# A change to a kernel

A Trainium2 kernel in raw Bass. Each change is traced through the code before it is run; then its result is given, and at the end why.

## The inputs

From the reference program:

~~~python
kernel_name = 'mk_adaln_ffn_d2_seqx_r8_b1fe20'
~~~

The reference program's inputs, by name, type and shape:

~~~text
x: float32 [8, 128, 512]
itok_B_3_7: int32 [8]
itok_B_1_7: int32 [8]
L0_cond_weight: float32 [8, 512, 512]
L0_ffn_weight: float32 [512, 512]
L0_ffn_bias: float32 [512]
L0_ffn_lora_A: float32 [3, 16, 512]
L0_ffn_lora_B: float32 [3, 512, 16]
L0_ffn_lora_start_indices: int32 [4]
L1_cond_weight: float32 [512, 512]
L1_cond_bias: float32 [512]
L1_cond_lora_a_weights: float32 [8, 16, 512]
L1_cond_lora_b_weights: float32 [8, 512, 16]
L1_cond_scaling_factors: float32 [8]
L1_ffn_W: float32 [512, 512]
L1_ffn_b: float32 [512]
L1_ffn_A: float32 [512, 32]
L1_ffn_Bmat: float32 [32, 512]
L1_ffn_LiMEs: float32 [8, 32]
~~~

## The kernel

This version passes the check below. Parts that the changes do not touch are left out, as marked.

~~~python
from contextlib import ExitStack
import concourse.bass as bass
from concourse import mybir
F32 = mybir.dt.float32
F32R = mybir.dt.float32r
I32 = mybir.dt.int32
ALU = mybir.AluOpType
ACT = mybir.ActivationFunctionType
AX = mybir.AxisListType
P = 128
EPS = 1e-6
GAMMA = 0.5
SOFT_TOPK_TEMP = 0.5
ALPHA = 16.0
NB, S, D = 8, 128, 512
C = D // P
NP = NB // 2
NL0, R0 = 3, 16
NL1, R1 = 8, 16
K0, K1 = NL0 * R0, NL1 * R1
R, NE = 32, 8
NS = R + 2 * NE
SCALING = ALPHA / R
EARLY = {"small": C * NS, "b1": C * K1, "b2c": C, "s": 1, "b3": 1}
AL = {"a_t": C * P, "l_t": NE}
MIDDLE = {"bias": D, "a0": C * K0, "b0": D, "b1c": C}
# ... lines 27 to 30 left out
    at = 0
# ... lines 32 to 35 left out
def build(nc, id0, ids, x, W0, W1, W23, early, al, middle, late, out):
    NW = W0.shape[0]
    ctx = ExitStack()
    with ctx:
        def sb(name, shape, dt=F32):
            return ctx.enter_context(nc.sbuf_tensor(name, shape, dt))
        def sem(name):
            return ctx.enter_context(nc.semaphore(name))
        RING = 3
        w_in = sb("w_in", [P, RING, C * D])
        w_hi = sb("w_hi", [P, 2, C, D], F32R)
        w_lo = sb("w_lo", [P, 2, C, D], F32R)
        w1_hi = sb("w1_hi", [P, C, D], F32R)
        w1_lo = sb("w1_lo", [P, C, D], F32R)
        m_hi = sb("m_hi", [P, C, D], F32R)
        m_lo = sb("m_lo", [P, C, D], F32R)
        x_in = sb("x_in", [P, NP, C, 2 * S])
        x_hi = sb("x_hi", [P, NP, C, 2 * S], F32R)
        x_lo = sb("x_lo", [P, NP, C, 2 * S], F32R)
        c0_row = sb("c0_row", [P, 2, D])
        c0_hi = sb("c0_hi", [P, 2, C, 2 * S], F32R)
        c0_lo = sb("c0_lo", [P, 2, C, 2 * S], F32R)
# ... lines 58 to 61 left out
        a0_t = sb("a0_t", [P, C, 2 * K0], F32R)
        b0_hi = sb("b0_hi", [2 * K0, D], F32R)
# ... lines 64 to 66 left out
        be_hi = sb("be_hi", [K1, D], F32R)
        be_lo = sb("be_lo", [K1, D], F32R)
        ae = sb("ae", [P, C, 2 * NS], F32R)
        bes = sb("bes", [K1, 2 * NS], F32R)
        bm_parts = sb("bm_parts", [P, D], F32R)
        l_diag = sb("l_diag", [NB * NE, NB, R])
        early_t = sb("early_t", [P, width(EARLY)])
        middle_t = sb("middle_t", [P, width(MIDDLE)])
# ... lines 75 to 83 stand in the diff
        group_f = sb("group_f", [P, 3])
        ids_f = sb("ids_f", [P, NB + NL0 + 1])
# ... lines 86 to 92 left out
        r2d = sb("r2d", [2, 2])
# ... lines 94 to 104 left out
        small = early_t[:, place(EARLY, "small")].rearrange("p (c n) -> p c n", n=NS)
        b1_t = early_t[:, place(EARLY, "b1")].rearrange("p (c k) -> p c k", k=K1)
        b2_c = early_t[:, place(EARLY, "b2c")]
        s_c = early_t[:, place(EARLY, "s")]
        b3_c = early_t[:, place(EARLY, "b3")]
        bias_all = middle_t[:, place(MIDDLE, "bias")]
        a0_f = middle_t[:, place(MIDDLE, "a0")].rearrange("p (c k) -> p c k", k=K0)
        b0_f = middle_t[0:2 * K0, place(MIDDLE, "b0")]
# ... lines 113 to 115 left out
        l_rep = late_t[0:NB * NE, place(LATE, "lr")]
        x3 = x_in[:, NP - 1].rearrange("p c s -> p (c s)")
        be_f, bes_f = x3[:, 0:D], x3[:, D:D + NS]
        ae_f = x3[:, D + NS:D + NS + C * NS].rearrange("p (c n) -> p c n", n=NS)
        x2 = x_in[:, NP - 2].rearrange("p c s -> p (c s)")
        al_t = x2[0:R, 0:width(AL)]
# ... lines 122 to 127 stand in the diff
        free = [w_in[:, n] for n in range(RING)]
        z_t = free[0][0:2 * NS, 0:NB * S]
        zr = free[0][:, NB * S:NB * (S + NS)].rearrange("p (b n) -> p b n", n=NS)
        zp = free[0][:, NB * (S + NS):NB * (S + NS + R)].rearrange("p (b r) -> p b r", r=R)
        w_tok = free[0][0:NB * NE, NB * (S + NS + R):NB * (S + NS + R) + S]
        zs = free[1][:, 0:NB * P].rearrange("p (b g r) -> p b g r", b=NB, g=4)
        z_parts = c0_hi[:, 0].rearrange("p c s -> p (c s)").rearrange("p (b s) -> p b s", b=NB)
# ... lines 135 to 146 stand in the diff
        a0_hi_done, a0_done = sem("a0_hi_done"), sem("a0_done")
        b0_hi_done, b0_done = sem("b0_hi_done"), sem("b0_done")
# ... lines 149 to 158 stand in the diff
        low0_ready, low0_hi_done, low0_lo_done = sem("low0_ready"), sem("low0_hi_done"), sem("low0_lo_done")
        low1_ready, low1_hi_done, low1_lo_done = sem("low1_ready"), sem("low1_hi_done"), sem("low1_lo_done")
        y_ready, x1_summed = sem("y_ready"), sem("x1_summed")
        x1_hi_done, x1_lo_done = sem("x1_hi_done"), sem("x1_lo_done")
        al_ready, small_done = sem("al_ready"), sem("small_done")
        small_hi_done, small_lo_done = sem("small_hi_done"), sem("small_lo_done")
        bias_ready, be_ready, smalls_ready = sem("bias_ready"), sem("be_ready"), sem("smalls_ready")
        bias_done, be_scaled, be_done, ae_saved = sem("bias_done"), sem("be_scaled"), sem("be_done"), sem("ae_saved")
        ae_ready, aet_ready, aet_saved = sem("ae_ready"), sem("aet_ready"), sem("aet_saved")
        ae_summed, ae_done, bsm_step = sem("ae_summed"), sem("ae_done"), sem("bsm_step")
        bes_saved, bes_summed, bes_done = sem("bes_saved"), sem("bes_summed"), sem("bes_done")
# ... lines 170 to 173 left out
        rb_ready, lg_step, sub_done, ex_done = sem("rb_ready"), sem("lg_step"), sem("sub_done"), sem("ex_done")
# ... lines 175 to 183 left out
        def columns(step):
            return slice(0, D) if step < NB - 1 else slice(D // 2 * (step - NB + 1), D // 2 * (step - NB + 2))
        def f32(ap):
            return ap.bitcast(F32)
        def w23_in(c, which):
            at = 2 * D * (c % 2) + D * which
            return w_in[:, c // 2, at:at + D]
# ... lines 191 to 262 stand in the diff
                sp.dma_start(out[b][:, at], out_sb[:, b % 4, at]).then_inc(out_stored[b % 4], 16)
            for n in range(4):
# ... lines 265 to 303 stand in the diff
                                    channel_multiplier=1).then_inc(ldiag_step, 1)
            pool.wait_ge(ldiag_step, 1)
# ... lines 306 to 337 stand in the diff
                nc.scalar.copy(m_hi[:, m], bank[m][:]).then_inc(m_hi_done, 1)
            def low0_high(i):
# ... lines 340 to 343 left out
                for j in range(2):
                    at = slice(S * j, S * (j + 1))
                    last = nc.scalar.activation(low0_hi[:, at], bank[6][0:2 * K0, at], ACT.Copy,
                                                scale=mask0[0:2 * K0, 2 * i + j:2 * i + j + 1])
                last.then_inc(low0_hi_done, 1)
            def low1_high(i):
                act.wait_ge(low1_ready, i + 1)
                for j in range(2):
                    b = 2 * i + j
                    last = nc.scalar.activation(low1_hi[:, b], bank[7][:, S * j:S * (j + 1)], ACT.Copy,
# ... lines 354 to 359 stand in the diff
                    act.wait_ge(c0t_ready, b - 1)
                act.wait_ge(c0_ready, b + 1)
                nc.scalar.copy(c0_row[:, b % 2], bank[b % 2][:]).then_inc(c0_saved, 1)
            def c0_high(b):
                if b >= 4:
                    act.wait_ge(y_ready, 2 * (b // 2 - 1))
                act.wait_ge(c0t_ready, b + 1)
                nc.scalar.copy(tok(c0_hi[:, (b // 2) % 2], b),
                               bank[2 + b % 2][:].rearrange("p (c s) -> p c s", s=S)).then_inc(c0t_hi_done, 1)
# ... lines 369 to 410 stand in the diff
            nc.scalar.copy(bes[:, 0:NS], bes_f).then_inc(bes_saved, 1)
            act.wait_ge(ae_summed, 1)
            nc.scalar.copy(ae[:, :, 0:NS], ae_f).then_inc(ae_saved, 1)
            nc.scalar.copy(bm_parts[:], bm4).then_inc(bm_hi_done, 1)
            for i in range(1, NP):
# ... lines 416 to 440 left out
            nc.scalar.activation(gate[:], gate[:], ACT.Exp, scale=-1.0 / SOFT_TOPK_TEMP).then_inc(gate_exp, 1)
            act.wait_ge(zp_hi_done, 1)
            hi2 = f32(zp_hi[:]).unsqueeze(2).to_broadcast([P, NB, 2, R])
            nc.scalar.copy(zs[:, :, 0:2, :], hi2).then_inc(zs_hi_done, 1)
            act.wait_ge(zst_ready, 1)
            nc.scalar.copy(z_parts[:, 0:4], bank[4][:].rearrange("p (b s) -> p b s", s=S)).then_inc(zst_saved, 1)
            act.wait_ge(zst_ready, 2)
# ... lines 448 to 461 stand in the diff
                dve.wait_ge(c0t_hi_done, b + 1)
                nc.vector.tensor_tensor(tok(c0_lo[:, (b // 2) % 2], b),
                                        bank[2 + b % 2][:].rearrange("p (c s) -> p c s", s=S),
                                        f32(tok(c0_hi[:, (b // 2) % 2], b)), ALU.subtract).then_inc(c0t_lo_done, 1)
            def low0_low(i):
# ... lines 467 to 469 left out
                for j in range(2):
                    at = slice(S * j, S * (j + 1))
                    last = nc.vector.scalar_tensor_tensor(low0_lo[:, at], bank[6][0:2 * K0, at],
                                                          mask0[0:2 * K0, 2 * i + j:2 * i + j + 1],
                                                          f32(low0_hi[:, at]), ALU.mult, ALU.subtract)
                last.then_inc(low0_lo_done, 1)
            def low1_low(i):
                dve.wait_ge(low1_hi_done, i + 1)
                for j in range(2):
                    b = 2 * i + j
                    last = nc.vector.scalar_tensor_tensor(low1_lo[:, b], bank[7][:, S * j:S * (j + 1)],
                                                          mask1[:, b:b + 1], f32(low1_hi[:, b]),
                                                          ALU.mult, ALU.subtract)
                last.then_inc(low1_lo_done, 1)
            def small_saved(i):
                dve.wait_ge(zt_ready, i + 1)
                nc.vector.tensor_scalar(z_t[:, 2 * S * i:2 * S * (i + 1)],
                                        bank[ZT_BANK[i]][0:2 * NS, 0:2 * S],
                                        bias_small[:, 0:1], None, ALU.add).then_inc(zt_saved, 1)
            def m_low(m):
# ... lines 490 to 500 stand in the diff
                    y = bank[4 + h][:, 2 * S * (m % 2):2 * S * (m % 2 + 1)]
                    last = nc.vector.scalar_tensor_tensor(x_in[:, i, m], y, bias1_c[:, m:m + 1], x_in[:, i, m],
                                                          ALU.add, ALU.add)
                last.then_inc(x1_summed, 1)
            steps = [0]
            def masks():
                def step(ins):
                    steps[0] += 1
                    ins.then_inc(mask_step, 1)
                dve.wait_ge(iota_done, 1)
                step(nc.vector.tensor_copy(part_f[:], iota_i[:, 0:1]))
                step(nc.vector.tensor_copy(batch_f[:], iota_i[:, 1:1 + NB]))
                dve.wait_ge(ids_landed, 16)
                step(nc.vector.tensor_copy(ids_f[:], ids_i[:]))
                step(nc.vector.tensor_scalar(iota_i[:, 0:1], iota_i[:, 0:1], 4, None, ALU.logical_shift_right))
                dve.wait_ge(mask_step, steps[0])
                step(nc.vector.tensor_copy(group_f[:, 0:1], iota_i[:, 0:1]))
                step(nc.vector.tensor_scalar(group_f[:, 1:2], part_f[:], float(K0), float(-NL0), ALU.is_ge, ALU.mult))
                starts_f = ids_f[:, NB:]
                step(nc.vector.tensor_tensor(started[:], starts_f.unsqueeze(1).to_broadcast([P, NB, NL0 + 1]),
                                             batch_f[:].unsqueeze(2).to_broadcast([P, NB, NL0 + 1]), ALU.is_le))
                dve.wait_ge(mask_step, steps[0])
                step(nc.vector.tensor_reduce(seg_f[:], started[:], AX.X, ALU.add))
                step(nc.vector.scalar_tensor_tensor(group_f[:, 2:3], group_f[:, 0:1], 2.0, group_f[:, 1:2],
                                                    ALU.add, ALU.add))
                dve.wait_ge(mask_step, steps[0])
                nc.vector.tensor_scalar(mask0[:], seg_f[:], group_f[:, 2:3], None, ALU.is_equal)
# ... lines 528 to 561 stand in the diff
            nc.vector.tensor_reduce(bias_small[:], bank[4][0:2 * NS, 2 * NS:2 * NS + 2], AX.X,
                                    ALU.add).then_inc(bsm_step, 1)
# ... lines 564 to 590 stand in the diff
                    dve.wait_ge(bm_hi_done, 1)
                    for a in (1, 3):
                        at = slice(R * a, R * (a + 1))
# ... lines 594 to 602 stand in the diff
                                            ALU.subtract).then_inc(bes_done, 1)
                    dve.wait_ge(ae_saved, 2)
# ... lines 605 to 611 stand in the diff
            low0_low(NP - 1)
            low1_low(NP - 2)
            x1_sum(NP - 1, 0)
            x1_sum(NP - 1, 1)
            def small_sum(h):
                dve.wait_ge(zr_ready, h + 1)
                ps = bank[ZR_BANK[h]][:, 0:4 * 2 * NS].rearrange("p (b n) -> p b n", n=2 * NS)
                nc.vector.tensor_copy(zr[:, 4 * h:4 * h + 4], ps[:, :, 0:NS]).then_inc(zr_step, 1)
# ... lines 620 to 626 stand in the diff
            small_saved(3)
            small_sum(1)
            dve.wait_ge(zr_done, 2)
            nc.vector.tensor_reduce(top[:], zr[:, :, R:NS].rearrange("p b (g e) -> p g b e", g=2), AX.XY, ALU.max,
# ... lines 631 to 639 left out
            nc.vector.tensor_scalar(r2d[:], ident[0:2, 0:2], r2[:, 0:1], GAMMA, ALU.mult, ALU.mult).then_inc(r_done, 1)
            dve.wait_ge(rb_ready, 1)
            nc.vector.tensor_copy(r_b[:], bank[4][:, S:S + 2]).then_inc(lg_step, 1)
            dve.wait_ge(lg_step, 1)
            nc.vector.tensor_scalar(lgd[:], zr[:, :, R + NE:NS], r_b[:, 1:2], None, ALU.mult).then_inc(lg_step, 1)
            dve.wait_ge(lg_step, 2)
            nc.vector.scalar_tensor_tensor(lg[:], zr[:, :, R:R + NE], r_b[:, 0:1], lgd[:], ALU.mult,
                                           ALU.add).then_inc(lg_step, 1)
# ... lines 648 to 693 left out
            for step in range(NB + 1):
# ... lines 695 to 698 left out
                nc.vector.tensor_tensor(out_sb[:, b % 4, at], bank[OUT_BANK[step]][:, at], bias_all[:, at],
                                        ALU.add).then_inc(out_done, 1)
        @block.tensor
        def _(pe):
            mm = nc.tensor.matmul
            def product(o, parts, start=True, stop=True):
                for n, (st, mv) in enumerate(parts):
                    ins = mm(o, st, mv, start=start and n == 0, stop=stop and n == len(parts) - 1)
                return ins
            def three(hi, lo, mhi, mlo):
                return [(hi, mhi), (hi, mlo), (lo, mhi)]
            def wide(o, at, parts):
                for n, (st, mv) in enumerate(parts):
                    ins = mm(o[:, at:at + mv.shape[-1]], st, mv, start=n == 0, stop=n == len(parts) - 1)
                return ins
            def layer_a(b):
                i = b // 2
                if b >= 2:
                    pe.wait_ge(c0_saved, b - 1)
                else:
                    pe.wait_ge(m_lo_done, b + 1)
                pe.wait_ge(x_hi_done, i + 1)
# ... lines 721 to 727 stand in the diff
                    last = product(bank[b % 2][:], parts, start=h == 0, stop=h == 1)
                last.then_inc(c0_ready, 1)
            def turn_c0(b):
                pe.wait_ge(c0_saved, b + 1)
                if b >= 2:
                    pe.wait_ge(c0t_lo_done, b - 1)
                elif b == 1:
                    pe.wait_ge(m_lo_done, C)
                else:
                    pe.wait_ge(ae_summed, 1)
                for c in range(C):
                    last = nc.tensor.transpose(bank[2 + b % 2][:, S * c:S * (c + 1)], chunk(c0_row[:, b % 2], c),
                                               ident[:])
                last.then_inc(c0t_ready, 1)
            def low0(i):
# ... lines 743 to 748 left out
                parts = []
                for c in range(C):
                    parts += [(a0_t[:, c], c0_hi[:, i % 2, c]), (a0_t[:, c], c0_lo[:, i % 2, c])]
                product(bank[6][0:2 * K0, 0:2 * S], parts).then_inc(low0_ready, 1)
            def layer_b(i, h):
                if i >= 1:
# ... lines 755 to 762 stand in the diff
                else:
                    pe.wait_ge(ae_saved, 1)
                for m in (2 * h, 2 * h + 1):
                    o = bank[4 + h][:, 2 * S * (m % 2):2 * S * (m % 2 + 1)]
                    parts = []
# ... lines 768 to 772 left out
                    last = product(o, three(chunk(b0_hi[:], m), chunk(b0_lo[:], m), low0_hi[:], low0_lo[:]),
                                   start=False)
                last.then_inc(y_ready, 1)
            def low1(i):
                pe.wait_ge(x1_lo_done, 2 * i + 2)
                if i >= 1:
                    pe.wait_ge(low1_lo_done, i)
                else:
                    pe.wait_ge(a1_done, 1)
                    pe.wait_ge(be_scaled, 1)
                parts = []
                for c in range(C):
# ... lines 785 to 791 stand in the diff
                pe.wait_ge(w3_lo_done, c + 1)
                for m in range(C):
                    mm(bank[m][:], chunk(w_hi[:, 1, c], m), w1_lo[:, c], start=False, stop=False)
# ... lines 795 to 807 stand in the diff
            pe.wait_ge(small_lo_done, 1)
            parts = []
# ... lines 810 to 834 stand in the diff
                last = nc.tensor.transpose(bank[2][:, 2 * NS * c:2 * NS * (c + 1)], chunk(ae_rows, c),
# ... lines 836 to 845 stand in the diff
                layer_b(i - 1, 0)
                turn_c0(2 * i)
                layer_a(2 * i + 1)
                layer_b(i - 1, 1)
                turn_c0(2 * i + 1)
            def small_outputs(i):
                parts = []
# ... lines 853 to 856 left out
                product(bank[ZT_BANK[i]][0:2 * NS, 0:2 * S], parts).then_inc(zt_ready, 1)
            def turn_small(i):
# ... lines 859 to 863 left out
                if i % 2 == 1:
                    last.then_inc(zr_ready, 1)
# ... lines 866 to 886 left out
            pe.wait_ge(x1_summed, 2 * NP - 1)
            small_outputs(2)
            pe.wait_ge(low0_lo_done, NP)
            turn_small(0)
            turn_small(1)
            pe.wait_ge(be_done, 1)
# ... lines 893 to 895 left out
            pe.wait_ge(x1_summed, 2 * NP)
# ... lines 897 to 903 left out
            nc.tensor.transpose(bank[4][0:2, 0:S], top[:], ident[:]).then_inc(topt_ready, 1)
# ... lines 905 to 911 stand in the diff
            nc.tensor.transpose(bank[5][0:NB * NE, 0:S], wgt[:].rearrange("p b e -> p (b e)"),
                                ident[:]).then_inc(wt_ready, 1)
# ... lines 914 to 916 left out
            mm(bank[4][:, 256:256 + NB * R], w_tok, l_diag[:].rearrange("k b r -> k (b r)"), start=True,
# ... lines 918 to 921 left out
            for b in range(NB):
                last = nc.tensor.transpose(bank[4 + b // 4][:, S * (b % 4):S * (b % 4 + 1)],
                                           zs[:, b].rearrange("p g r -> p (g r)"), ident[:])
                if b % 4 == 3:
                    last.then_inc(zst_ready, 1)
# ... lines 927 to 931 left out
            for step in range(6, NB + 1):
                pe.wait_ge(out_done, OUT_BANK.index(OUT_BANK[step]) + 1)
# ... lines 934 to 936 left out
ZR_BANK = [6, 2]
OUT_BANK = [0, 1, 3, 2, 7, 6, 0, 1, 3]
# ... lines 939 to 955 left out
    small = np.zeros((P, C, NS), np.float32)
# ... lines 957 to 961 left out
    ids = np.concatenate([v["itok_B_1_7"], v["L0_ffn_lora_start_indices"]]).astype(np.int32)
# ... lines 963 to 988 left out
~~~

## The check

Each version is built for the chip and then run in the instruction-level simulator with its race detector on. The run must end, and the outputs must be finite and agree with the reference within bounds. A version can fail by a data race, a semaphore race, a deadlock, NaN or inf, wrong values, a read of memory that it has not written, or a refusal by the build. The simulator fills memory that was never written with NaN and refuses most reads of bytes that still belong to an earlier tile. The race detector takes semaphore waits and drains, with what follows from them, as order. Queue order serves between TensorE's matmuls and transposes, except in the row-tile case below; on another engine it does not order a compute instruction's write after an earlier compute instruction's read, whatever the distance. It also counts as data races, when nothing orders them, two engines on one PSUM bank and 32-partition quadrant, reads included; two matmuls from different row tiles of one tiling mode into one bank and quadrant; and two Pool instructions in which different Q7 cores both read or both write the same 16 partitions, the cores being counted from each operand's start partition. A wait on an engine's compute instruction covers its earlier compute instructions. Most reads of SBUF or PSUM bytes last written under another tensor's name are refused, padding included.

## Change 1, to the kernel above

~~~diff
--- before.py
+++ after.py
@@ -75,9 +75,11 @@
         late_t = sb("late_t", [P, width(LATE)])
         bias_small = sb("bias_small", [2 * NS, 1])
         b2_parts = sb("b2_parts", [P, C, 2], F32R)
+        warm = sb("warm", [P, D], mybir.dt.bfloat16)
         ident = sb("ident", [P, P])
         ident_r = sb("ident_r", [P, P], F32R)
-        ones2 = sb("ones2", [2, P])
+        ones_f = sb("ones_f", [P, P])
+        ones_r = sb("ones_r", [P, P], F32R)
         ids_i = sb("ids_i", [P, NB + NL0 + 1], I32)
         iota_i = sb("iota_i", [P, 1 + NB], I32)
         part_f = sb("part_f", [P, 1])
@@ -122,6 +124,9 @@
         a_t = al_t[:, place(AL, "a_t")].rearrange("p (c k) -> p c k", k=P)
         l_t = al_t[:, place(AL, "l_t")]
         ae_rows = c0_row[0:2 * NS, 1]
+        bw = c0_row[:, 0]
+        bw_hi = c0_lo[:, 0, 0:2].rearrange("p c s -> p (c s)")
+        bw_lo = c0_lo[:, 0, 2:4].rearrange("p c s -> p (c s)")
         b1_hi = c0_hi[:, 1, 0:2].rearrange("p c s -> p (c s)").rearrange("p (c k) -> p c k", k=K1)
         b1_lo = c0_hi[:, 1, 2:4].rearrange("p c s -> p (c s)").rearrange("p (c k) -> p c k", k=K1)
         small_parts = c0_hi[:, 0, :, 0:2 * NS]
@@ -135,12 +140,16 @@
         out_sb = free[2].rearrange("p (n d) -> p n d", d=D)
         bank = [ctx.enter_context(nc.psum_tensor(f"bank{n}", [P, D], F32)) for n in range(8)]
         w23_landed = [sem(f"w23_landed{c}") for c in range(C)]
-        w_landed = [[sem(f"w_landed{n}_{h}") for h in range(2)] for n in range(RING)]
+        w2_0_landed = sem("w2_0_landed")
+        w_landed = [[sem(f"w_landed{b}_{h}") for h in range(2)] for b in range(NB)]
+        w1_landed = [sem(f"w1_landed{h}") for h in range(2)]
         x_landed = [sem(f"x_landed{i}") for i in range(NP)]
         early_landed, al_landed, ids_landed = sem("early_landed"), sem("al_landed"), sem("ids_landed")
         middle_landed, late_landed = sem("middle_landed"), sem("late_landed")
         out_stored = [sem(f"out_stored{n}") for n in range(4)]
         ident_zero, ident_done, iota_done = sem("ident_zero"), sem("ident_done"), sem("iota_done")
+        warm_done, ones_r_done = sem("warm_done"), sem("ones_r_done")
+        bw_step, bw_hi_done, bw_lo_done = sem("bw_step"), sem("bw_hi_done"), sem("bw_lo_done")
         ones_done, ldiag_step = sem("ones_done"), sem("ldiag_step")
         ident_r_done, bm_hi_done, bm_done = sem("ident_r_done"), sem("bm_hi_done"), sem("bm_done")
         mask_step, masks_done = sem("mask_step"), sem("masks_done")
@@ -149,10 +158,10 @@
         a1_hi_done, a1_done = sem("a1_hi_done"), sem("a1_done")
         b1_hi_done, b1_lo_done = sem("b1_hi_done"), sem("b1_lo_done")
         b2_hi_done, b2_lo_done = sem("b2_hi_done"), sem("b2_lo_done")
-        w2_hi_done, w2_lo_done = sem("w2_hi_done"), sem("w2_lo_done")
+        w2_hi0_done, w2_hi_done, w2_lo_done = sem("w2_hi0_done"), sem("w2_hi_done"), sem("w2_lo_done")
         w3_hi_done, w3_lo_done = sem("w3_hi_done"), sem("w3_lo_done")
-        w_hi_done, w_lo0_done, w_lo1_done = sem("w_hi_done"), sem("w_lo0_done"), sem("w_lo1_done")
-        w1_hi_done, w1_lo0_done, w1_lo1_done = sem("w1_hi_done"), sem("w1_lo0_done"), sem("w1_lo1_done")
+        w_hi_done, w_lo_done = sem("w_hi_done"), sem("w_lo_done")
+        w1_hi_done, w1_lo_done = sem("w1_hi_done"), sem("w1_lo_done")
         x_hi_done, x_lo_done = sem("x_hi_done"), sem("x_lo_done")
         c0_ready, c0_saved = sem("c0_ready"), sem("c0_saved")
         c0t_ready, c0t_hi_done, c0t_lo_done = sem("c0t_ready"), sem("c0t_hi_done"), sem("c0t_lo_done")
@@ -191,72 +200,41 @@
         order = [0, 1, "w1"] + list(range(2, NB))
         def w_slot(b):
             n = order.index(b)
-            return (n + 2) % RING, 16 * (n // RING + 1)
+            return (n + 2) % RING
         def raw(b, h):
             half = C * D // 2
-            return w_in[:, w_slot(b)[0], half * h:half * (h + 1)].rearrange("p (c d) -> p c d", d=D)
+            return w_in[:, w_slot(b), half * h:half * (h + 1)].rearrange("p (c d) -> p c d", d=D)
         def part(ap, h):
             return ap[:, 2 * h:2 * h + 2]
         block = ctx.enter_context(nc.Block())
         @block.sync
         def _(sp):
-            which = {}
-            def read_ids(batches):
-                for b in batches:
-                    which[b] = sp.value_load(id0[0:1, b:b + 1], min_val=0, max_val=NW - 1)
             def load_x(i):
                 sp.dma_start(x_in[:, i].rearrange("p c s -> p (c s)"), x[i]).then_inc(x_landed[i], 16)
-            def load_w(b):
-                slot = w_slot(b)[0]
-                n = order.index(b)
-                if n in (1, 2):
-                    sp.wait_ge(w2_lo_done, 2 * n)
-                    sp.wait_ge(w3_lo_done, 2 * n)
-                elif n >= 3 and order[n - 3] == "w1":
-                    sp.wait_ge(w1_hi_done, 2)
-                    sp.wait_ge(w1_lo0_done, 1)
-                    sp.wait_ge(w1_lo1_done, 1)
-                elif n >= 3:
-                    sp.wait_ge(w_hi_done, 2 * order[n - 3] + 2)
-                    sp.wait_ge(w_lo0_done, order[n - 3] + 1)
-                    sp.wait_ge(w_lo1_done, order[n - 3] + 1)
-                half = C * D // 2
-                for h in range(2):
-                    dst = w_in[:, slot, half * h:half * (h + 1)]
-                    if b == "w1":
-                        sp.dma_start(dst, W1[:, half * h:half * (h + 1)]).then_inc(w_landed[slot][h], 16)
-                    else:
-                        src = W0[bass.ds(which[b], 1), :, half * h:half * (h + 1)]
-                        sp.dma_start(dst.unsqueeze(1), src.rearrange("w p n -> p w n")).then_inc(w_landed[slot][h], 16)
             for c in range(C):
                 at = 2 * D * (c % 2)
-                sp.dma_start(w_in[:, c // 2, at:at + 2 * D], W23[c]).then_inc(w23_landed[c], 16)
-            sp.dma_start(al_t, al).then_inc(al_landed, 16)
-            sp.dma_start(early_t[:], early).then_inc(early_landed, 16)
-            sp.dma_start(ids_i[:], ids).then_inc(ids_landed, 16)
+                if c == 0:
+                    sp.dma_start(w_in[:, 0, D:2 * D], W23[0][:, D:2 * D]).then_inc(w23_landed[0], 16)
+                    sp.dma_start(w_in[:, 0, 0:D], W23[0][:, 0:D]).then_inc(w2_0_landed, 16)
+                else:
+                    sp.dma_start(w_in[:, c // 2, at:at + 2 * D], W23[c]).then_inc(w23_landed[c], 16)
             load_x(0)
-            read_ids((0, 1))
-            load_w(0)
-            load_w(1)
-            load_w("w1")
+            slot, half = w_slot("w1"), C * D // 2
+            sp.wait_ge(w2_lo_done, 4)
+            sp.wait_ge(w3_lo_done, 4)
+            sp.wait_ge(bw_step, 4)
+            for h in range(2):
+                sp.dma_start(w_in[:, slot, half * h:half * (h + 1)],
+                             W1[:, half * h:half * (h + 1)]).then_inc(w1_landed[h], 16)
             sp.dma_start(middle_t[:], middle).then_inc(middle_landed, 16)
             load_x(1)
-            read_ids((2, 3))
-            load_w(2)
             sp.dma_start(late_t[:], late).then_inc(late_landed, 16)
-            load_w(3)
-            read_ids((4, 5))
-            load_w(4)
             sp.wait_ge(al_ready, 1)
             load_x(2)
-            read_ids((6, 7))
-            load_w(5)
             sp.wait_ge(be_done, 1)
             sp.wait_ge(bes_done, 1)
             sp.wait_ge(ae_done, 1)
             load_x(3)
-            load_w(6)
-            load_w(7)
             for step in range(NB + 1):
                 b, at = min(step, NB - 1), columns(step)
                 sp.wait_ge(out_done, step + 1)
@@ -265,39 +243,38 @@
                 sp.wait_ge(out_stored[n], 32 if n < 3 else 48)
         @block.gpsimd
         def _(pool):
+            def load_w(b):
+                which = pool.value_load(id0[0:1, b:b + 1], min_val=0, max_val=NW - 1)
+                slot = w_slot(b)
+                n = order.index(b)
+                if n == 1:
+                    pool.wait_ge(w2_lo_done, 2)
+                    pool.wait_ge(w3_lo_done, 2)
+                    pool.wait_ge(bw_step, 2)
+                elif n >= 3 and order[n - 3] == "w1":
+                    pool.wait_ge(w1_hi_done, 2)
+                    pool.wait_ge(w1_lo_done, 2)
+                elif n >= 3:
+                    pool.wait_ge(w_hi_done, 2 * order[n - 3] + 2)
+                    pool.wait_ge(w_lo_done, 2 * order[n - 3] + 2)
+                half = C * D // 2
+                for h in range(2):
+                    dst = w_in[:, slot, half * h:half * (h + 1)]
+                    src = W0[bass.ds(which, 1), :, half * h:half * (h + 1)]
+                    pool.dma_start(dst.unsqueeze(1), src.rearrange("w p n -> p w n")).then_inc(w_landed[b][h], 16)
+            pool.dma_start(ids_i[:], ids).then_inc(ids_landed, 16)
+            pool.dma_start(al_t, al).then_inc(al_landed, 16)
+            pool.dma_start(early_t[:], early).then_inc(early_landed, 16)
+            nc.gpsimd.iota(iota_i[:, 0:1], [[0, 1]], base=0, channel_multiplier=1)
+            nc.gpsimd.iota(iota_i[:, 1:1 + NB], [[1, NB]], base=0, channel_multiplier=0).then_inc(iota_done, 1)
+            load_w(0)
             nc.gpsimd.memset(ident[:], 0.0).then_inc(ident_zero, 1)
             pool.wait_ge(ident_zero, 1)
             nc.gpsimd.affine_select(out=ident[:], in_=ident[:], compare_op=ALU.not_equal, fill=1.0, base=0,
                                     pattern=[[-1, P]], channel_multiplier=1).then_inc(ident_done, 1)
-            nc.gpsimd.memset(ones2[:], 1.0).then_inc(ones_done, 1)
-            nc.gpsimd.iota(iota_i[:, 0:1], [[0, 1]], base=0, channel_multiplier=1)
-            nc.gpsimd.iota(iota_i[:, 1:1 + NB], [[1, NB]], base=0, channel_multiplier=0).then_inc(iota_done, 1)
-            def x_low(i):
-                pool.wait_ge(x_hi_done, i + 1)
-                nc.gpsimd.tensor_tensor(x_lo[:, i], x_in[:, i], f32(x_hi[:, i]), ALU.subtract).then_inc(x_lo_done, 1)
-            def x1_low(i, h):
-                pool.wait_ge(x1_hi_done, 2 * i + h + 1)
-                nc.gpsimd.tensor_tensor(part(x_lo[:, i], h), part(x_in[:, i], h), f32(part(x_hi[:, i], h)),
-                                        ALU.subtract).then_inc(x1_lo_done, 1)
-            def w_low(b):
-                if b >= 2:
-                    pool.wait_ge(c0_ready, b - 1)
-                elif b == 1:
-                    pool.wait_ge(ae_ready, 1)
-                pool.wait_ge(w_hi_done, 2 * b + 2)
-                nc.gpsimd.tensor_tensor(part(w_lo[:, b % 2], 1), raw(b, 1), f32(part(w_hi[:, b % 2], 1)),
-                                        ALU.subtract).then_inc(w_lo1_done, 1)
-            x_low(0)
-            w_low(0)
-            w_low(1)
-            pool.wait_ge(bias_ready, 1)
-            pool.wait_ge(w1_hi_done, 2)
-            nc.gpsimd.tensor_tensor(part(w1_lo[:], 1), raw("w1", 1), f32(part(w1_hi[:], 1)),
-                                    ALU.subtract).then_inc(w1_lo1_done, 1)
-            x_low(1)
-            w_low(2)
-            pool.wait_ge(be_scaled, 2)
-            nc.gpsimd.tensor_tensor(be_lo[:], be_f, f32(be_hi[:]), ALU.subtract).then_inc(be_done, 1)
+            nc.gpsimd.memset(ones_f[:], 1.0).then_inc(ones_done, 1)
+            load_w(1)
+            load_w(2)
             pool.wait_ge(late_landed, 16)
             nc.gpsimd.affine_select(out=l_diag[:], in_=l_rep.unsqueeze(1).to_broadcast([NB * NE, NB, R]),
                                     compare_op=ALU.is_ge, fill=0.0, base=0, pattern=[[-NE, NB], [0, R]],
@@ -306,32 +283,25 @@
             nc.gpsimd.affine_select(out=l_diag[:], in_=l_diag[:], compare_op=ALU.is_ge, fill=0.0,
                                     base=NE - 1, pattern=[[NE, NB], [0, R]],
                                     channel_multiplier=-1).then_inc(ldiag_step, 1)
-            for i in range(1, NP):
-                w_low(2 * i + 1)
-                if i + 1 < NP:
-                    x_low(i + 1)
-                    w_low(2 * i + 2)
-                x1_low(i - 1, 0)
-                x1_low(i - 1, 1)
+            for b in range(3, NB):
+                load_w(b)
         @block.scalar
         def _(act):
             def x_high(i):
                 act.wait_ge(x_landed[i], 16)
                 nc.scalar.copy(x_hi[:, i], x_in[:, i]).then_inc(x_hi_done, 1)
             def w_high(b, half=range(2)):
-                slot, landed = w_slot(b)
                 for h in half:
                     if b >= 2 and h == 0:
                         act.wait_ge(c0_ready, b - 1)
                     elif b == 1 and h == 0:
                         act.wait_ge(ae_ready, 1)
-                    act.wait_ge(w_landed[slot][h], landed)
+                    act.wait_ge(w_landed[b][h], 16)
                     nc.scalar.copy(part(w_hi[:, b % 2], h), raw(b, h)).then_inc(w_hi_done, 1)
             def w1_high():
-                slot, landed = w_slot("w1")
-                act.wait_ge(bias_ready, 1)
+                act.wait_ge(be_ready, 1)
                 for h in range(2):
-                    act.wait_ge(w_landed[slot][h], landed)
+                    act.wait_ge(w1_landed[h], 16)
                     nc.scalar.copy(part(w1_hi[:], h), raw("w1", h)).then_inc(w1_hi_done, 1)
             def m_high(m):
                 act.wait_ge(m_ready, m + 1)
@@ -354,6 +324,8 @@
                                                 scale=mask1[:, b:b + 1])
                 last.then_inc(low1_hi_done, 1)
             def save_c0(b):
+                if b == 0:
+                    act.wait_ge(bw_lo_done, 1)
                 if b == 1:
                     act.wait_ge(aet_ready, 1)
                 if b >= 2:
@@ -369,42 +341,46 @@
             def x1_high(i, h):
                 act.wait_ge(x1_summed, 2 * i + h + 1)
                 nc.scalar.copy(part(x_hi[:, i], h), part(x_in[:, i], h)).then_inc(x1_hi_done, 1)
-            act.wait_ge(ident_done, 1)
-            nc.scalar.copy(ident_r[:], ident[:]).then_inc(ident_r_done, 1)
             for c in range(C):
                 act.wait_ge(w23_landed[c], 16)
                 nc.scalar.copy(w1_hi[:, c], w23_in(c, 1)).then_inc(w3_hi_done, 1)
-                nc.scalar.copy(w_hi[:, 1, c], w23_in(c, 0)).then_inc(w2_hi_done, 1)
-            act.wait_ge(early_landed, 16)
+                if c >= 1:
+                    nc.scalar.copy(w_hi[:, 1, c], w23_in(c, 0)).then_inc(w2_hi_done, 1)
+                if c == 1:
+                    act.wait_ge(early_landed, 16)
+                    act.wait_ge(al_ready, 1)
+                    nc.scalar.copy(small[:, :, R + NE:NS],
+                                   bank[4][:, 0:C * NE].rearrange("p (c e) -> p c e", e=NE)).then_inc(small_done, 1)
+                    act.wait_ge(small_done, 1)
+                    nc.scalar.copy(small_parts[:, :, 0:NS], small).then_inc(small_hi_done, 1)
             nc.scalar.copy(b1_hi, b1_t).then_inc(b1_hi_done, 1)
-            act.wait_ge(al_ready, 1)
-            nc.scalar.copy(small[:, :, R + NE:NS],
-                           bank[4][:, 0:C * NE].rearrange("p (c e) -> p c e", e=NE)).then_inc(small_done, 1)
-            act.wait_ge(small_done, 1)
-            nc.scalar.copy(small_parts[:, :, 0:NS], small).then_inc(small_hi_done, 1)
+            act.wait_ge(ident_done, 1)
+            nc.scalar.copy(ident_r[:], ident[:]).then_inc(ident_r_done, 1)
             x_high(0)
             w_high(0)
+            act.wait_ge(bw_step, 4)
+            nc.scalar.copy(bw_hi, bw).then_inc(bw_hi_done, 1)
             for m in range(C):
                 m_high(m)
             w_high(1)
             act.wait_ge(ae_ready, 1)
             nc.scalar.copy(ae_rows, bank[5][0:2 * NS, :]).then_inc(ae_saved, 1)
+            save_c0(0)
             act.wait_ge(be_ready, 1)
             nc.scalar.activation(be_f, bank[7][:], ACT.Copy, scale=s_c).then_inc(be_scaled, 1)
             act.wait_ge(be_scaled, 1)
             nc.scalar.copy(be_hi[:], be_f).then_inc(be_scaled, 1)
-            w1_high()
-            act.wait_ge(smalls_ready, 1)
-            nc.scalar.activation(bes_f, bank[4][:, 0:NS], ACT.Copy, scale=s_c).then_inc(bes_saved, 1)
-            x_high(1)
-            act.wait_ge(middle_landed, 16)
-            nc.scalar.copy(a0_t[:, :, 0:K0], a0_f).then_inc(a0_hi_done, 1)
-            save_c0(0)
-            nc.scalar.copy(b0_hi[:], b0_f).then_inc(b0_hi_done, 1)
             w_high(2)
             save_c0(1)
             c0_high(0)
+            act.wait_ge(smalls_ready, 1)
+            nc.scalar.activation(bes_f, bank[4][:, 0:NS], ACT.Copy, scale=s_c).then_inc(bes_saved, 1)
+            w1_high()
+            act.wait_ge(middle_landed, 16)
+            nc.scalar.copy(a0_t[:, :, 0:K0], a0_f).then_inc(a0_hi_done, 1)
             c0_high(1)
+            x_high(1)
+            nc.scalar.copy(b0_hi[:], b0_f).then_inc(b0_hi_done, 1)
             act.wait_ge(late_landed, 16)
             nc.scalar.copy(a1_hi[:], a1_f).then_inc(a1_hi_done, 1)
             act.wait_ge(bes_summed, 1)
@@ -448,14 +424,18 @@
             nc.scalar.copy(z_parts[:, 4:8], bank[5][:].rearrange("p (b s) -> p b s", s=S)).then_inc(zst_saved, 1)
         @block.vector
         def _(dve):
+            def x_low(i):
+                dve.wait_ge(x_hi_done, i + 1)
+                nc.vector.tensor_tensor(x_lo[:, i], x_in[:, i], f32(x_hi[:, i]), ALU.subtract).then_inc(x_lo_done, 1)
             def w_low(b):
                 if b >= 2:
                     dve.wait_ge(c0_ready, b - 1)
                 elif b == 1:
                     dve.wait_ge(ae_ready, 1)
-                dve.wait_ge(w_hi_done, 2 * b + 1)
-                nc.vector.tensor_tensor(part(w_lo[:, b % 2], 0), raw(b, 0), f32(part(w_hi[:, b % 2], 0)),
-                                        ALU.subtract).then_inc(w_lo0_done, 1)
+                for h in range(2):
+                    dve.wait_ge(w_hi_done, 2 * b + h + 1)
+                    nc.vector.tensor_tensor(part(w_lo[:, b % 2], h), raw(b, h), f32(part(w_hi[:, b % 2], h)),
+                                            ALU.subtract).then_inc(w_lo_done, 1)
             def c0_low(b):
                 if b >= 4:
                     dve.wait_ge(y_ready, 2 * (b // 2 - 1))
@@ -490,11 +470,10 @@
                 dve.wait_ge(m_hi_done, m + 1)
                 nc.vector.tensor_tensor(m_lo[:, m], bank[m][:], f32(m_hi[:, m]),
                                         ALU.subtract).then_inc(m_lo_done, 1)
-            def x1_low(i):
-                for h in range(2):
-                    dve.wait_ge(x1_hi_done, 2 * i + h + 1)
-                    nc.vector.tensor_tensor(part(x_lo[:, i], h), part(x_in[:, i], h), f32(part(x_hi[:, i], h)),
-                                            ALU.subtract).then_inc(x1_lo_done, 1)
+            def x1_low(i, h):
+                dve.wait_ge(x1_hi_done, 2 * i + h + 1)
+                nc.vector.tensor_tensor(part(x_lo[:, i], h), part(x_in[:, i], h), f32(part(x_hi[:, i], h)),
+                                        ALU.subtract).then_inc(x1_lo_done, 1)
             def x1_sum(i, h):
                 dve.wait_ge(y_ready, 2 * i + h + 1)
                 for m in (2 * h, 2 * h + 1):
@@ -528,34 +507,54 @@
                 nc.vector.tensor_scalar(mask1[:], ids_f[:, 0:NB], group_f[:, 0:1], None,
                                         ALU.is_equal).then_inc(masks_done, 1)
                 dve.wait_ge(masks_done, 1)
+            nc.vector.memset(warm[:], 0.0).then_inc(warm_done, 1)
+            masks()
             for c in range(C):
+                if c == 0:
+                    dve.wait_ge(w2_0_landed, 16)
+                    nc.vector.tensor_copy(w_hi[:, 1, 0], w23_in(0, 0)).then_inc(w2_hi0_done, 1)
                 dve.wait_ge(w3_hi_done, c + 1)
                 nc.vector.tensor_tensor(w1_lo[:, c], w23_in(c, 1), f32(w1_hi[:, c]),
                                         ALU.subtract).then_inc(w3_lo_done, 1)
-                dve.wait_ge(w2_hi_done, c + 1)
+                dve.wait_ge(w2_hi_done if c else w2_hi0_done, c or 1)
                 nc.vector.tensor_tensor(w_lo[:, 1, c], w23_in(c, 0), f32(w_hi[:, 1, c]),
                                         ALU.subtract).then_inc(w2_lo_done, 1)
-            dve.wait_ge(early_landed, 16)
+                dve.wait_ge(early_landed, 16)
+                if c == 0:
+                    nc.vector.tensor_scalar(bw, w23_in(c, 1), b2_c[:, c:c + 1], None, ALU.mult).then_inc(bw_step, 1)
+                else:
+                    dve.wait_ge(bw_step, c)
+                    nc.vector.scalar_tensor_tensor(bw, w23_in(c, 1), b2_c[:, c:c + 1], bw, ALU.mult,
+                                                   ALU.add).then_inc(bw_step, 1)
+                if c == 1:
+                    dve.wait_ge(small_hi_done, 1)
+                    nc.vector.tensor_tensor(small_parts[:, :, NS:2 * NS], small, f32(small_parts[:, :, 0:NS]),
+                                            ALU.subtract).then_inc(small_lo_done, 1)
             nc.vector.tensor_copy(b2_parts[:, :, 0], b2_c).then_inc(b2_hi_done, 1)
             dve.wait_ge(b2_hi_done, 1)
             nc.vector.tensor_tensor(b2_parts[:, :, 1], b2_c, f32(b2_parts[:, :, 0]),
                                     ALU.subtract).then_inc(b2_lo_done, 1)
             dve.wait_ge(b1_hi_done, 1)
             nc.vector.tensor_tensor(b1_lo, b1_t, f32(b1_hi), ALU.subtract).then_inc(b1_lo_done, 1)
-            dve.wait_ge(small_hi_done, 1)
-            nc.vector.tensor_tensor(small_parts[:, :, NS:2 * NS], small, f32(small_parts[:, :, 0:NS]),
-                                    ALU.subtract).then_inc(small_lo_done, 1)
-            masks()
+            dve.wait_ge(ones_done, 1)
+            nc.vector.tensor_copy(ones_r[:], ones_f[:]).then_inc(ones_r_done, 1)
+            x_low(0)
             w_low(0)
+            dve.wait_ge(bw_hi_done, 1)
+            nc.vector.tensor_tensor(bw_lo, bw, f32(bw_hi), ALU.subtract).then_inc(bw_lo_done, 1)
             for m in range(C):
                 m_low(m)
             w_low(1)
             dve.wait_ge(bias_ready, 1)
             dve.wait_ge(middle_landed, 16)
             nc.vector.tensor_tensor(bias_all, bank[6][:], bias_all, ALU.add).then_inc(bias_done, 1)
-            dve.wait_ge(w1_hi_done, 1)
-            nc.vector.tensor_tensor(part(w1_lo[:], 0), raw("w1", 0), f32(part(w1_hi[:], 0)),
-                                    ALU.subtract).then_inc(w1_lo0_done, 1)
+            dve.wait_ge(aet_ready, 1)
+            aet = bank[2][:, 0:2 * C * NS].rearrange("p (c n) -> p c n", n=2 * NS)
+            nc.vector.tensor_copy(ae_f, aet[:, :, 0:NS]).then_inc(aet_saved, 1)
+            dve.wait_ge(aet_saved, 1)
+            nc.vector.tensor_tensor(ae_f, aet[:, :, NS:], ae_f, ALU.add).then_inc(ae_summed, 1)
+            w_low(2)
+            c0_low(0)
             dve.wait_ge(bes_saved, 1)
             nc.vector.scalar_tensor_tensor(bes_f, bank[4][:, NS:2 * NS], s_c, bes_f, ALU.mult,
                                            ALU.add).then_inc(bes_summed, 1)
@@ -564,27 +563,25 @@
             dve.wait_ge(bsm_step, 1)
             nc.vector.tensor_tensor(bias_small[R:R + NE], bias_small[R:R + NE], b3_c[R:R + NE],
                                     ALU.add).then_inc(bsm_step, 1)
+            for h in range(2):
+                dve.wait_ge(w1_hi_done, h + 1)
+                nc.vector.tensor_tensor(part(w1_lo[:], h), raw("w1", h), f32(part(w1_hi[:], h)),
+                                        ALU.subtract).then_inc(w1_lo_done, 1)
             dve.wait_ge(a0_hi_done, 1)
             nc.vector.tensor_tensor(a0_t[:, :, K0:2 * K0], a0_f, f32(a0_t[:, :, 0:K0]),
                                     ALU.subtract).then_inc(a0_done, 1)
-            dve.wait_ge(aet_ready, 1)
-            aet = bank[2][:, 0:2 * C * NS].rearrange("p (c n) -> p c n", n=2 * NS)
-            nc.vector.tensor_copy(ae_f, aet[:, :, 0:NS]).then_inc(aet_saved, 1)
-            dve.wait_ge(aet_saved, 1)
-            nc.vector.tensor_tensor(ae_f, aet[:, :, NS:], ae_f, ALU.add).then_inc(ae_summed, 1)
+            c0_low(1)
+            x_low(1)
             dve.wait_ge(b0_hi_done, 1)
             nc.vector.tensor_tensor(b0_lo[:], b0_f, f32(b0_hi[:]), ALU.subtract).then_inc(b0_done, 1)
-            w_low(2)
-            c0_low(0)
-            c0_low(1)
             for i in range(1, NP):
-                if i >= 2:
-                    w_low(2 * i + 1)
+                w_low(2 * i + 1)
                 low0_low(i - 1)
                 if i == 1:
-                    w_low(2 * i + 1)
                     dve.wait_ge(a1_hi_done, 1)
                     nc.vector.tensor_tensor(a1_lo[:], a1_f, f32(a1_hi[:]), ALU.subtract).then_inc(a1_done, 1)
+                    dve.wait_ge(be_scaled, 2)
+                    nc.vector.tensor_tensor(be_lo[:], be_f, f32(be_hi[:]), ALU.subtract).then_inc(be_done, 1)
                 if i >= 2:
                     low1_low(i - 2)
                 if i == 2:
@@ -594,9 +591,9 @@
                         nc.vector.tensor_tensor(bm_parts[at], bm4[at], f32(bm_parts[at]),
                                                 ALU.subtract).then_inc(bm_done, 1)
                 x1_sum(i - 1, 0)
+                c0_low(2 * i)
                 if i + 1 < NP:
                     w_low(2 * i + 2)
-                c0_low(2 * i)
                 if i == 1:
                     dve.wait_ge(bes_saved, 2)
                     nc.vector.tensor_tensor(bes[:, NS:2 * NS], bes_f, f32(bes[:, 0:NS]),
@@ -605,7 +602,11 @@
                     nc.vector.tensor_tensor(ae[:, :, NS:2 * NS], ae_f, f32(ae[:, :, 0:NS]),
                                             ALU.subtract).then_inc(ae_done, 1)
                 x1_sum(i - 1, 1)
+                x1_low(i - 1, 0)
+                if i + 1 < NP:
+                    x_low(i + 1)
                 c0_low(2 * i + 1)
+                x1_low(i - 1, 1)
             dve.wait_ge(bsm_step, 2)
             small_saved(0)
             small_saved(1)
@@ -620,7 +621,8 @@
                 dve.wait_ge(zr_step, h + 1)
                 nc.vector.tensor_tensor(zr[:, 4 * h:4 * h + 4], ps[:, :, NS:2 * NS], zr[:, 4 * h:4 * h + 4],
                                         ALU.add).then_inc(zr_done, 1)
-            x1_low(NP - 1)
+            x1_low(NP - 1, 0)
+            x1_low(NP - 1, 1)
             small_saved(2)
             low1_low(NP - 1)
             small_sum(0)
@@ -721,7 +723,7 @@
                 pe.wait_ge(x_lo_done, i + 1)
                 for h in range(2):
                     pe.wait_ge(w_hi_done, 2 * b + h + 1)
-                    pe.wait_ge((w_lo0_done, w_lo1_done)[h], b + 1)
+                    pe.wait_ge(w_lo_done, 2 * b + h + 1)
                     parts = []
                     for c in (2 * h, 2 * h + 1):
                         parts += three(tok(x_hi[:, i, c], b), tok(x_lo[:, i, c], b), w_hi[:, b % 2, c], w_lo[:, b % 2, c])
@@ -755,8 +757,7 @@
                     pe.wait_ge(x1_summed, 2 * (i - 1) + h + 1)
                 elif h == 0:
                     pe.wait_ge(w1_hi_done, 2)
-                    pe.wait_ge(w1_lo0_done, 1)
-                    pe.wait_ge(w1_lo1_done, 1)
+                    pe.wait_ge(w1_lo_done, 2)
                     pe.wait_ge(bes_summed, 1)
                     pe.wait_ge(bsm_step, 1)
                     pe.wait_ge(b0_done, 1)
@@ -785,7 +786,7 @@
                     parts += three(a1_hi[:, c], a1_lo[:, c], x_hi[:, i, c], x_lo[:, i, c])
                 product(bank[7][:, 0:2 * S], parts).then_inc(low1_ready, 1)
             def m_chunk(c):
-                pe.wait_ge(w2_hi_done, c + 1)
+                pe.wait_ge(w2_hi_done if c else w2_hi0_done, c or 1)
                 pe.wait_ge(w3_hi_done, c + 1)
                 for m in range(C):
                     mm(bank[m][:], chunk(w_hi[:, 1, c], m), w1_hi[:, c], start=c == 0, stop=False)
@@ -795,13 +796,16 @@
                 pe.wait_ge(w2_lo_done, c + 1)
                 for m in range(C):
                     mm(bank[m][:], chunk(w_lo[:, 1, c], m), w1_hi[:, c], start=False, stop=False)
-            for c in range(C - 1):
+            pe.wait_ge(warm_done, 1)
+            for _ in range(8):
+                mm(bank[5][:], warm[:, 0:P], warm[:], start=True, stop=True)
+            for c in range(C):
                 m_chunk(c)
-            pe.wait_ge(al_landed, 16)
-            for c in range(C):
-                last = mm(bank[4][:, NE * c:NE * (c + 1)], a_t[:, c], l_t, start=True, stop=True)
-            last.then_inc(al_ready, 1)
-            m_chunk(C - 1)
+                if c == 0:
+                    pe.wait_ge(al_landed, 16)
+                    for k in range(C):
+                        last = mm(bank[4][:, NE * k:NE * (k + 1)], a_t[:, k], l_t, start=True, stop=True)
+                    last.then_inc(al_ready, 1)
             pe.wait_ge(ident_r_done, 1)
             for m in range(C):
                 mm(chunk(bank[m][:], m), ident_r[:], ident_r[:], start=False, stop=True).then_inc(m_ready, 1)
@@ -810,25 +814,15 @@
             for c in range(C):
                 parts += [(small_parts[:, c], w_hi[:, 1, c]), (small_parts[:, c], w_lo[:, 1, c])]
             product(bank[5][0:2 * NS, :], parts).then_inc(ae_ready, 1)
+            layer_a(0)
+            pe.wait_ge(bw_lo_done, 1)
+            pe.wait_ge(ones_r_done, 1)
+            product(bank[6][:], [(ones_r[:], bw_hi), (ones_r[:], bw_lo)]).then_inc(bias_ready, 1)
             pe.wait_ge(b1_lo_done, 1)
             parts = []
             for c in range(C):
                 parts += three(b1_hi[:, c], b1_lo[:, c], w1_hi[:, c], w1_lo[:, c])
             product(bank[7][:], parts).then_inc(be_ready, 1)
-            pe.wait_ge(b2_lo_done, 1)
-            parts = []
-            for c in range(C):
-                hi, lo = (b2_parts[:, c, k:k + 1].to_broadcast([P, P]) for k in (0, 1))
-                parts += three(hi, lo, w1_hi[:, c], w1_lo[:, c])
-            product(bank[6][:], parts).then_inc(bias_ready, 1)
-            pe.wait_ge(small_done, 1)
-            parts = []
-            for c in range(C):
-                parts += [(b1_hi[:, c], small_parts[:, c]), (b1_lo[:, c], small_parts[:, c, 0:NS])]
-            wide(bank[4], 0, parts)
-            product(bank[4][0:2 * NS, 2 * NS:2 * NS + 2],
-                    [(small_parts[:, c], b2_parts[:, c]) for c in range(C)]).then_inc(smalls_ready, 1)
-            layer_a(0)
             pe.wait_ge(ae_saved, 1)
             pe.wait_ge(m_lo_done, 3)
             for c in range(C):
@@ -836,10 +830,19 @@
                                            ident[0:2 * NS, 0:2 * NS])
             last.then_inc(aet_ready, 1)
             layer_a(1)
+            pe.wait_ge(small_done, 1)
+            pe.wait_ge(b2_lo_done, 1)
+            parts = []
+            for c in range(C):
+                parts += [(b1_hi[:, c], small_parts[:, c]), (b1_lo[:, c], small_parts[:, c, 0:NS])]
+            wide(bank[4], 0, parts)
+            product(bank[4][0:2 * NS, 2 * NS:2 * NS + 2],
+                    [(small_parts[:, c], b2_parts[:, c]) for c in range(C)]).then_inc(smalls_ready, 1)
             turn_c0(0)
-            turn_c0(1)
             for i in range(1, NP):
                 layer_a(2 * i)
+                if i == 1:
+                    turn_c0(1)
                 low0(i - 1)
                 if i >= 2:
                     low1(i - 2)
@@ -905,7 +908,7 @@
             second_layer(1, range(3, C))
             pe.wait_ge(r_done, 1)
             pe.wait_ge(ones_done, 1)
-            mm(bank[4][:, S:S + 2], ones2[:], r2d[:], start=True, stop=True).then_inc(rb_ready, 1)
+            mm(bank[4][:, S:S + 2], ones_f[0:2], r2d[:], start=True, stop=True).then_inc(rb_ready, 1)
             second_layer(2)
             second_layer(3)
             pe.wait_ge(wgt_done, 1)
~~~

### Trace

1. Hunks in order.
 - Buffers: `warm` (bf16) and `ones_f`/`ones_r` [128,128] replace `ones2`. Aliases added: `bw` = `c0_row[:, 0]`, `bw_hi`/`bw_lo` in `c0_lo[:, 0]`.
 - Semaphores: one pair of `w_landed` per batch, `w1_landed`, `w2_0_landed`, `bw_step`, `warm_done`; `w_lo_done` and `w1_lo_done` are merged.
 - SP: loses the W0 loads, splits W23 chunk 0, and guards W1.
 - Pool: takes ids, al, early and the W0 loads, and loses every subtraction.
 - ACT: chunk 0 of w2 goes to DVE, the small parts move into the chunk loop, `save_c0(0)`, `w_high(2)`, `save_c0(1)` and `c0_high(0)` move forward, `x_high(1)` moves behind `c0_high(1)`.
 - DVE: takes `x_low`, all of `w_low`, `x1_low`, `be_lo` and the bias sum `bw`; `x_low(1)` follows `c0_low(1)`.
 - PE: eight warm matmuls on bank 5, al after chunk 0, bias by ones on bank 6, smalls after `layer_a(1)`, `turn_c0(1)` behind `layer_a(2)`, `ones_f[0:2]` for r2d.

2. Ring slots. `w_slot(b)` is (n+2)%3. Batch 0 (n=0) takes slot 2, which holds no W23 chunk. Batch 1 (n=1) takes slot 0, which holds chunks 0 and 1. Its readers are the high copies, the lows and `bw`. Pool waits `w2_lo_done` 2, `w3_lo_done` 2 and `bw_step` 2, and each low follows its own high copy. W1 (n=2) takes slot 1, and SP waits 4, 4, 4. Batch 2 (n=3) reuses slot 2 after `w_hi_done` 2 and `w_lo_done` 2. Batch 3 (n=4) has order[1]=1 and waits 4 and 4. Batch 4 (n=5) follows "w1" and waits 2 and 2. Every reuse is guarded.

3. Start-up order: does the early part stall? DVE runs the `warm` memset, then `masks()`, which needs only Pool's iota and the ids DMA. At c=0 it copies w2 chunk 0, subtracts, and starts `bw`. PE `m_chunk(0)` needs `w2_hi0_done` 1, `w3_lo_done` 1 and `w2_lo_done` 1, then al after `al_landed`. ACT at c=1 waits `al_ready` 1, which follows `m_chunk(0)`, and gives `w2_hi_done` 1 first. DVE at c=1 waits `w2_hi_done` 1, then `small_hi_done` 1, which ACT gives in its own c=1 trip. At c=3 the wait is `w2_hi_done` 3, and ACT gives exactly three. No cycle arises here.

4. New operands. The bias product takes `ones_r`, `bw_hi` and `bw_lo`, F32R on both sides, N=512, one bank. Both are written first: `ones_r_done` and `bw_lo_done` are waited, and `bw_lo` follows `bw_hi_done`. `ones_f[0:2]` is [2,128] against `r2d` [2,2], so K=2 matches. `warm` is bf16 on both sides, and `warm_done` guards it. Summing the products over chunks into `bw` and then over partitions by ones gives the same bias as b2 times W3, so the value stands.

5. Alias lifetimes. Does `save_c0(0)` overwrite `bw` too soon? It waits `bw_lo_done` 1, DVE's last read; ACT's own read has been waited on by DVE before `bw_lo`. Does `c0_low(0)` overwrite `bw_hi` while PE reads it? DVE waits `bias_ready` 1 earlier in its stream. Does `c0_high(0)` overwrite `small_parts` before the smalls product has read it? It waits `c0t_ready` 1, from `turn_c0(0)`, which PE issues after the smalls product, and that wait covers PE's earlier instructions. These hold.

6. Bank 5 gets the warm products, then the ae product with `start` at its first matmul, both on PE. Bank 4 gets al, is read by ACT up to `small_done`, and PE waits `small_done` 1 before the smalls. Bank 2: `turn_c0(0)` waits `ae_summed` 1, and DVE now forms that sum before `w_low(2)`.

7. Now the streams around batches 1 and 2. PE prints:
 - `layer_a(1)`, smalls, `turn_c0(0)`;
 - loop i=1: `layer_a(2 * i)`, then `if i == 1: turn_c0(1)`.
 `layer_a(2)` has i = 2//2 = 1 inside and waits `c0_saved` 1, `x_hi_done` 2 and `x_lo_done` 2, followed by `w_hi_done` 5 and 6 and `w_lo_done` 5 and 6.

8. Who brings `x_hi_done` to 2? `x_high(0)` gives 1. The next `x_high` on ACT is `x_high(1)`. ACT's list there is `w_high(2)`, `save_c0(1)`, `c0_high(0)`, the bes copy, `w1_high()`, the a0 copy, `c0_high(1)`, `x_high(1)`. `c0_high(1)` has `act.wait_ge(c0t_ready, b + 1)`, that is 2.

9. Who brings `c0t_ready` to 2? Only `turn_c0` increments it: `turn_c0(0)` gives 1 and `turn_c0(1)` gives 2. `turn_c0(1)` stands behind `layer_a(2)` on PE's in-order stream. Thus PE in `layer_a(2)` waits for `x_high(1)`, and ACT in `c0_high(1)` waits for `turn_c0(1)`. Each is blocked ahead of what the other needs.

10. Could another producer break the cycle? The printed `x_high` is the only writer of `x_hi_done`; `x1_high` increments `x1_hi_done` and Pool has no compute on x. The left-out lines 416 to 440 lie after `x_high(1)` on ACT. Lines 721 to 727 show the `x_lo_done` wait directly, and the `x_hi_done` wait is printed as context. DVE repeats the cycle: `c0_low(1)` waits `c0t_hi_done` 2 from ACT's `c0_high(1)` and stands before `x_low(1)`, which would give `x_lo_done` 2. In the older order `x_high(1)` preceded both c0 highs and `turn_c0(1)` preceded `layer_a(2)`.

11. Does anything stop the run before this? `w1_high` needs `be_ready`, given before `layer_a(1)`. bes needs `smalls_ready`, given before `turn_c0(0)`. a0 needs the middle DMA, which SP issues after W1. ACT does reach `c0_high(1)`. `w_high(2)` and `w_low(2)` complete from `c0_ready` 1 and batch 2's load, so PE is held by x alone.

12. Weighing: slot reuse, aliases and banks up to this point are ordered by their waits. The cycle in steps 8 to 10 is met on every schedule, with no race found ahead of it. The forecast is a deadlock: PE at `x_hi_done` ≥ 2, ACT at `c0t_ready` ≥ 2, DVE at `c0t_hi_done` ≥ 2.

Verdict before the run: it deadlocks (chance of passing: 2 in 100).

### Result

The version deadlocked.

~~~text
DeadlockException: Deadlock detected!
simulate(): machine quiescent with 15 timeline(s) still parked — deadlock:
  Core 0: ACT waits for PE, PE waits for ACT.
  Core 0: ACT is stuck at I-379 (TensorCopy, kernel.py:339): c0t_ready (Sem174) is 1 and must be >= 2. PE I-1040 (Matmult, kernel.py:741) would add 1, but comes 19 instructions after I-1019, where PE is stuck; 6 more instructions w
~~~

## Trying a fix

Steps 8 to 10 hold: I-379 is `c0_high(1)`, with `c0t_ready` 1 against 2; PE at I-1019 stands 19 instructions ahead of I-1040 in `turn_c0(1)`. The message is cut there. Restoring `turn_c0(1)` before `layer_a(2)` frees ACT and DVE together, leaving their new orders intact.

~~~diff
--- before.py
+++ after.py
@@ -840,8 +840,7 @@
                     [(small_parts[:, c], b2_parts[:, c]) for c in range(C)]).then_inc(smalls_ready, 1)
             turn_c0(0)
+            turn_c0(1)
             for i in range(1, NP):
                 layer_a(2 * i)
-                if i == 1:
-                    turn_c0(1)
                 low0(i - 1)
                 if i >= 2:
~~~

`turn_c0(1)` needs only `c0_saved` 2 and `m_lo_done` 4, both given without `x_high(1)`. It brings `c0t_ready` to 2, so `c0_high(1)`, `c0_low(1)` and both x splits follow, and `layer_a(2)` gets its counts. No buffer or increment changes. The remaining risk is a second cycle in the loop, where DVE now waits for `x1_high` and `x_high` on ACT, whose loop order is left out, or a race past the old stop. Chance of passing: 82 in 100.

The patched version passed the check.

The run confirms the cause and the one-hunk patch, and also passes the loop order on ACT that the forecast could not see; the patched version was not run on a chip. The patch cures the cycle. It gives up one part of the change: `turn_c0(1)` and its wait for `c0_saved` 2 again precede `layer_a(2)` on PE. By the code, moving `x_high(1)` ahead of `c0_high(1)` and `x_low(1)` ahead of `c0_low(1)` is another place to mend.

## Why change 1 failed

An instruction behind a blocked one on the same in-order engine cannot supply what unblocks it. This follows from the code's semaphores, and the Trainium skill's PSUM page supports it: ScalarE and VectorE queues are strict FIFO, and matmuls start in program order.

In the first kernel `x_high(1)` stood before both c0 highs, `turn_c0(1)` before `layer_a(2)`, and `x_low(1)` ran on Pool. A chip would hang too (not run).

The trace in hindsight. The forecast was right. Steps 7 to 9 decided it: `layer_a(2)` before `turn_c0(1)`, and `c0_high(1)` before `x_high(1)`. Step 10's DVE loop follows from the printed waits, though the printed message names only ACT and PE; one move on PE opens both loops, so the run does not test them apart. The result confirms step 11's claim that ACT reaches `c0_high(1)`. The patch leaves the new aliases, banks and slot reuse alone, and the check found no fault in them in the patched version. Step 10 mentioned left-out lines but did not rest on them.

To carry over. When instructions are reordered on in-order engines, write each engine's new sequence and check that the waits close no cycle: the increment that a wait needs must not stand, directly or through further engines, behind a wait that only an instruction after the first wait can meet. Here the high and low parts of x stood behind `c0_high(1)` and `c0_low(1)`, which need the postponed transpose, and the transpose stood behind the product that needs those parts.
